# A change to a kernel

A Trainium2 kernel in Tile for eight cores. Each change is traced through the code before it is run; then its result is given, and at the end why.

## The inputs

From the reference program:

~~~python
kernel_name = 'mk_prb_d1_jaxref_r8_0d6f52'
_drawn_inputs = setup_float32
def setup_float32(seed: int=0):
    np.random.seed(seed)
    _w = jnp.asarray
    def _L0_attn_setup():
        import jax, jax.numpy as jnp
        import numpy as np
        DIM_IN, DIM_K, DIM_V, N_QUERY = (128, 128, 128, 8)
        def _kaiming_uniform(key, shape):
            fan_in = shape[-2] if len(shape) > 1 else shape[-1]
            gain = 1.0 / np.sqrt(3.0)
            bound = gain * np.sqrt(3.0 / fan_in)
            return jax.random.uniform(key, shape, jnp.float32, -bound, bound)
        key = jax.random.key(0)
        kx, kq, kk, kv, ko = jax.random.split(key, 5)
        x = jax.random.normal(kx, (4, 256, DIM_IN), dtype=jnp.float32)
        proj_q = _kaiming_uniform(kq, (N_QUERY, DIM_IN, DIM_K))
        proj_k = _kaiming_uniform(kk, (DIM_IN, DIM_K))
        proj_v = _kaiming_uniform(kv, (DIM_IN, DIM_V))
        proj_o = _kaiming_uniform(ko, (N_QUERY, DIM_IN, DIM_V))
        return {'x': x, 'proj_q': proj_q, 'proj_k': proj_k, 'proj_v': proj_v, 'proj_o': proj_o}
    _L0_attn_in = _L0_attn_setup()
    def _L0_ffn_setup():
        import jax, jax.numpy as jnp
        import numpy as np
        A, M, H = (4, 128, 128)
        E, N = (8, 512)
        key = jax.random.key(0)
        kx, k1, k2 = jax.random.split(key, 3)
        x = jax.random.normal(kx, (A, M, H), dtype=jnp.float32)
        w1 = jax.random.normal(k1, (E, H, N), dtype=jnp.float32) * 0.02
        w2 = jax.random.normal(k2, (E, N, H), dtype=jnp.float32) * 0.02
        return {'x': x, 'w1': w1, 'w2': w2}
    _L0_ffn_in = _L0_ffn_setup()
    _d = {'L0_attn_x': _L0_attn_in['x'], 'L0_attn_proj_q': _L0_attn_in['proj_q'], 'L0_attn_proj_k': _L0_attn_in['proj_k'], 'L0_attn_proj_v': _L0_attn_in['proj_v'], 'L0_attn_proj_o': _L0_attn_in['proj_o'], 'L0_ffn_w1': _L0_ffn_in['w1'], 'L0_ffn_w2': _L0_ffn_in['w2']}
    _x0 = _d['L0_attn_x']
    _d['L0_attn_x'] = jax.random.normal(jax.random.fold_in(jax.random.key(0), 1), (8, 1024, 128), dtype=_x0.dtype)
    del _x0
    return _d
def setup_float32(seed=0):
    import zlib
    import numpy as np
    out = dict(_drawn_inputs(seed))
    spreads = {}
    factors = {}
    for name, (base, spread) in spreads.items():
        noise = np.random.default_rng([zlib.crc32(name.encode()), seed]).standard_normal(out[name].shape)
        drawn = base * np.exp(spread * noise) if base else spread * noise
        out[name] = jnp.asarray(drawn.astype(out[name].dtype))
    for name, factor in factors.items():
        out[name] = (out[name] * factor).astype(out[name].dtype)
    return out
def setup_inputs():
    return {k: jnp.asarray(v).astype(jnp.bfloat16) for k, v in setup_float32(0).items()}
~~~

## The kernel

This version passes the check below.

~~~python
from contextlib import ExitStack
import concourse.bass as bass
from concourse import mybir
from concourse.libnrt import PhysicalAddress, get_dma_mask_from_physical, logical_to_physical_core_id
from concourse.masks import make_identity
BF = mybir.dt.bfloat16
F32 = mybir.dt.float32
ACT = mybir.ActivationFunctionType
ALU = mybir.AluOpType
ET = mybir.EngineType
CORES = ("core_a", "core_b", "hbm")
NH = 8
NB = 8
CB = 2
NC = NB // CB
CQ = CB * 128
GROUP = [list(range(8))]
def input_shard_spec():
    return {
        "L0_attn_x": (CORES, None, None),
        "L0_ffn_w1": (CORES, None, None),
        "L0_ffn_w2": (CORES, None, None),
    }
def kernel(tc, ins, outs):
    nc = tc.nc
    x = ins["L0_attn_x"][0].rearrange("(p j) d -> p j d", j=NB)
    wq, wk = ins["L0_attn_proj_q"], ins["L0_attn_proj_k"]
    wv, wo = ins["L0_attn_proj_v"], ins["L0_attn_proj_o"]
    w1, w2 = ins["L0_ffn_w1"][0], ins["L0_ffn_w2"][0]
    out = outs[0][:, :, :].rearrange("r (p j) d -> p r (j d)", j=NB)
    with ExitStack() as ctx:
        const = ctx.enter_context(tc.sbuf_pool(name="const", bufs=1))
        ptp = ctx.enter_context(tc.sbuf_pool(name="ptp", bufs=4))
        small = ctx.enter_context(tc.sbuf_pool(name="small", bufs=4))
        ring = ctx.enter_context(tc.psum_pool(name="ring", bufs=3))
        accp = ctx.enter_context(tc.psum_pool(name="accp", bufs=2))
        def ctile(shape, dt, name):
            return const.tile(shape, dt, name=name)
        xt = ctile([128, NB, 128], BF, "xt")
        wk_t = ctile([128, 128], BF, "wk_t")
        wv_t = ctile([128, 128], BF, "wv_t")
        wo_t = ctile([128, 4, 2, 128], BF, "wo_t")
        wq_t = ctile([128, NH, 128], BF, "wq_t")
        w1_t = ctile([128, 512], BF, "w1_t")
        w2_t = ctile([128, 4, 128], BF, "w2_t")
        wor = wo[:, :, :].rearrange("(a two) d v -> a (two d) v", two=2).rearrange("a (p e) v -> p a e v", e=2)
        wqr = wq[:, :, :].rearrange("h d k -> d h k")
        nc.sync.dma_start(out=xt[:, 0:4], in_=x[:, 0:4])
        nc.scalar.dma_start(out=xt[:, 4:8], in_=x[:, 4:8])
        nc.sync.dma_start(out=wo_t[:], in_=wor)
        nc.scalar.dma_start(out=wv_t[:], in_=wv[:, :])
        nc.scalar.preload_act_table_set("natural_log_exp_and_others")
        nc.sync.dma_start(out=wk_t[:], in_=wk[:, :])
        nc.sync.dma_start(out=wq_t[:, 0:2], in_=wqr[:, 0:2])
        nc.sync.dma_start(out=wq_t[:, 2:8], in_=wqr[:, 2:8])
        nc.sync.dma_start(out=w1_t[:], in_=w1[:, :])
        nc.sync.dma_start(out=w2_t[:], in_=w2[:, :].rearrange("(c n) h -> n c h", n=128))
        warm = ctile([128, 512], BF, "warm")
        nc.vector.memset(warm[:], 0.0)
        eps_t = ctile([128, 1], F32, "eps_t")
        nc.vector.memset(eps_t[:], 1e-5)
        ident = ctile([128, 128], BF, "ident")
        make_identity(nc, ident[:])
        qv = ctile([128, NB, NH, 258], BF, "qv")
        nc.gpsimd.memset(qv[:, :, :, 256:257], 1.0)
        mean_w = ctile([128, 1], BF, "mean_w")
        nc.vector.memset(mean_w[:], 1.0 / 512)
        xn = ctile([128, NB, 128], BF, "xn")
        xnT = ctile([128, NB, 128], BF, "xnT")
        xnTf = xnT[:].rearrange("p j t -> p (j t)")
        kT = ctile([128, NB, 128], BF, "kT")
        xbar = ctile([128, 1], BF, "xbar")
        nkbar = ctile([128, 1], F32, "nkbar")
        yacc = ctile([128, NB, 128], F32, "yacc")
        yout = ctile([128, NB, 128], BF, "yout")
        every = ctile([128, NC, 8, CQ], BF, "every")
        woT = ctile([128, 1152], BF, "woT")
        bw = ctile([128, NH, 128], BF, "bw")
        ge = ctile([128, 128], BF, "ge")
        gall = ctile([128, 8, 128], BF, "gall")
        g_t = ctile([128, 128], BF, "g_t")
        def slot(dt=F32):
            return ring.tile([128, 1024], dt, name="slot", tag="slot")
        def flat(ap):
            return ap.rearrange("p a b -> p (a b)")
        cc = ctx.enter_context(tc.collective(replica_groups=GROUP, shared_outs=[gall[:], every[:]], sems=1 + NC))
        ctx.enter_context(tc.manual_schedule(engines={ET.PE, ET.Activation, ET.DVE, ET.SP}))
        st = ctile([128, NB, 6], F32, "st")
        mv = ctile([128, NB, 2], F32, "mv")
        lnv = ctile([128, NB], F32, "lnv")
        rstd = ctile([128, NB], F32, "rstd")
        def stats(js):
            for j in js:
                nc.vector.bn_stats(st[:, j], xt[:, j])
        def aggr(js):
            for j in js:
                nc.vector.bn_aggr(mv[:, j], st[:, j])
            sl = slice(js[0], js[-1] + 1)
            nc.scalar.activation(lnv[:, sl], mv[:, sl, 1], ACT.Ln, bias=eps_t[:])
            nc.scalar.activation(rstd[:, sl], lnv[:, sl], ACT.Exp, scale=-0.5)
        def apply(js):
            for j in js:
                nc.vector.tensor_scalar(xn[:, j], xt[:, j], mv[:, j, 0:1], rstd[:, j:j + 1],
                                        ALU.subtract, ALU.mult)
        def transposes(u):
            xps[u] = slot(BF)
            for i in range(4):
                nc.tensor.transpose(xps[u][:, i * 128:(i + 1) * 128], xn[:, 4 * u + i], ident[:])
        def evac_transposes(u):
            nc.vector.tensor_copy(xnTf[:, u * 512:(u + 1) * 512], xps[u][:, 0:512])
        xps = {}
        def wo_transposes(u):
            ps = slot(BF)
            if u == 0:
                nc.tensor.transpose(ps[:, 0:128], wv_t[:], ident[:])
            for i in range(4):
                nc.tensor.transpose(ps[:, 128 + i * 128:256 + i * 128], wo_t[:, 2 * u + i // 2, i % 2], ident[:])
            if u == 0:
                nc.scalar.copy(woT[:, 0:640], ps[:, 0:640])
            else:
                nc.scalar.copy(woT[:, 640:1152], ps[:, 128:640])
        def bw_half(u):
            ps = slot()
            rhs = woT[:, 128 + u * 512:640 + u * 512].rearrange("v (a e p) -> v a p e", a=2, e=2)
            nc.tensor.matmul(ps[:, 0:512], woT[:, 0:128], rhs, start=True, stop=True)
            nc.scalar.copy(flat(bw[:, 4 * u:4 * u + 4]), ps[:, 0:512])
        ps = slot()
        for i in range(7):
            nc.tensor.matmul(ps[:, 0:512], warm[:, 0:128], warm[:], start=True, stop=True)
        stats(range(0, 4))
        aggr(range(0, 4))
        stats(range(4, 8))
        wo_transposes(0)
        apply(range(0, 4))
        bw_half(0)
        transposes(0)
        aggr(range(4, 8))
        evac_transposes(0)
        kps = accp.tile([128, 512], F32, name="acc", tag="acc")
        for j in range(4):
            nc.tensor.matmul(kps[:, 0:1], xn[:, j], mean_w[:], start=(j == 0), stop=(j == 3))
        nc.vector.tensor_copy(xbar[:], kps[:, 0:1])
        nc.tensor.matmul(kps[:, 1:2], wk_t[:], xbar[:], start=True, stop=True)
        nc.vector.tensor_scalar(nkbar[:], kps[:, 1:2], -1.0, None, ALU.mult)
        items = []
        def k_item(u):
            def fill(ps):
                if u == 1:
                    transposes(1)
                    evac_transposes(1)
                nc.tensor.matmul(ps[:, 0:512], wk_t[:], xnTf[:, u * 512:(u + 1) * 512], start=True, stop=True)
            def evac(ps):
                nc.scalar.activation(flat(kT[:, 4 * u:4 * u + 4]), ps[:, 0:512], ACT.Identity, bias=nkbar[:])
                if u == 0:
                    apply(range(4, 8))
            items.append((fill, evac, None))
        def p_item(h, u, eng):
            def fill(ps):
                nc.tensor.matmul(ps[:, 0:512], wq_t[:, h], xnTf[:, u * 512:(u + 1) * 512], start=True, stop=True)
                for i in range(4):
                    nc.tensor.matmul(ps[:, 512 + i * 128:640 + i * 128], xnT[:, 4 * u + i], bw[:, h],
                                     start=True, stop=True)
            def evac(ps):
                dst = qv[:, 4 * u:4 * u + 4, h, 0:256].rearrange("p j (t d) -> p t j d", t=2)
                src = ps[:].rearrange("p (t j d) -> p t j d", t=2, j=4)
                if eng == "a":
                    nc.scalar.copy(dst, src)
                else:
                    nc.vector.tensor_copy(dst, src)
            items.append((fill, evac, None))
        accs = {}
        def s_item(h, c, s):
            state = {}
            def fill(ps):
                for i in range(4):
                    nc.tensor.matmul(ps[:, i * CQ:(i + 1) * CQ], kT[:, s * 4 + i], qv[:, c * CB:(c + 1) * CB, h, 0:128],
                                     start=True, stop=True)
            def evac(ps):
                state["pt"] = pt = ptp.tile([128, 4, CQ], BF, name="pt", tag="pt")
                nc.scalar.activation(flat(pt[:]), ps[:], ACT.Exp)
            def post():
                pt = state["pt"]
                if s == 0:
                    accs[h, c] = accp.tile([128, 512], F32, name="acc", tag="acc")
                acc = accs[h, c]
                for i in range(4):
                    kb = s * 4 + i
                    for qb in range(CB):
                        nc.tensor.matmul(acc[:, qb * 129:(qb + 1) * 129], pt[:, i, qb * 128:(qb + 1) * 128],
                                         qv[:, kb, h, 128:257], start=(kb == 0 and qb == 0),
                                         stop=(kb == NB - 1 and qb == CB - 1), skip_group_check=True)
                if s == 1:
                    finish(h, c)
            items.append((fill, evac, post))
        def ffn_item():
            def fill(ps):
                for j in range(NB):
                    nc.tensor.matmul(ps[:, j * 128:(j + 1) * 128], xnT[:, j], g_t[:], start=True, stop=True)
            def evac(ps):
                nc.vector.tensor_tensor(flat(yacc[:, 0:CB]), ps[:, 0:CQ], flat(yacc[:, 0:CB]), ALU.add)
                nc.vector.tensor_tensor(flat(yacc[:, CB:NB]), ps[:, CQ:1024], flat(xt[:, CB:NB]), ALU.add)
            items.append((fill, evac, None))
        def finish(h, c):
            acc = accs.pop((h, c))
            rl = small.tile([128, CB], F32, name="rl", tag="rl")
            a = acc[:, 0:CB * 129].rearrange("p (j d) -> p j d", j=CB)
            nc.vector.reciprocal(rl[:], a[:, :, 128])
            for i in range(CB):
                b = c * CB + i
                prev = xt[:, b] if c == 0 and h == 0 else yacc[:, b]
                nc.vector.scalar_tensor_tensor(yout[:, b] if h == NH - 1 else yacc[:, b],
                                               a[:, i, 0:128], rl[:, i:i + 1], prev, ALU.mult, ALU.add)
            if h == NH - 1:
                gather(c)
        def ffn_weights():
            w1T = ctile([128, 4, 128], BF, "w1T")
            ps = slot(BF)
            for c in range(4):
                nc.tensor.transpose(ps[:, c * 128:(c + 1) * 128], w1_t[:, c * 128:(c + 1) * 128], ident[:])
            nc.vector.tensor_copy(flat(w1T[:]), ps[:, 0:512])
            def second():
                ps = slot()
                for c in range(4):
                    nc.tensor.matmul(ps[:, 0:128], w1T[:, c], w2_t[:, c], start=(c == 0), stop=(c == 3))
                nc.vector.tensor_copy(ge[:], ps[:, 0:128])
                inc = cc.remote_dma_broadcast_einops(gall[:], ge[:], remote_sem=cc.sems[0], repeat="R p f -> S p R f")
                cc.wait_inc(cc.sems[0], inc, acquire=[gall[:]])
                gs = ctile([128, 4, 128], F32, "gs")
                nc.gpsimd.tensor_tensor(gs[:], gall[:, 0:4], gall[:, 4:8], ALU.add)
                nc.gpsimd.tensor_tensor(gs[:, 0:2], gs[:, 0:2], gs[:, 2:4], ALU.add)
                nc.gpsimd.tensor_tensor(g_t[:], gs[:, 0], gs[:, 1], ALU.add)
            return second
        def gather(c):
            mine = flat(yout[:, c * CB:(c + 1) * CB])
            cols = slice(c * CQ, (c + 1) * CQ)
            nc.sync.dma_start(out=out[:, 0, cols], in_=mine)
            for arm in tc.SwitchCoreId([ET.Pool, ET.SP], n=256):
                rank = arm.logical % 8
                phys = [logical_to_physical_core_id(arm.logical - rank + r, arm.node_id_4) for r in range(8)]
                root = [p for p in range(128) if physical(p, arm.node_id_4) == arm.logical - rank][0]
                masks = {}
                for r in range(1, 8):
                    p = [p for p in range(128) if physical(p, arm.node_id_4) == arm.logical - rank + r][0]
                    masks[r] = get_dma_mask_from_physical(p, root)
                if rank == 0:
                    total = sum(bin(m).count("1") for m in masks.values())
                    cc.wait_inc(cc.sems[1 + c], total, acquire=[every[:, c]])
                    nc.sync.dma_start(out=out[:, 1:8, cols], in_=every[:, c, 1:8])
                else:
                    pa = PhysicalAddress.from_phys(root, node_id=arm.node_id_4)
                    cc.remote_dma(every[:, c, rank], mine, remote_sem=cc.sems[1 + c],
                                  pid=pa.pnc, routing_id=pa.rid, dma_engine_mask=masks[rank])
        def physical(p, node):
            from concourse.libnrt import physical_to_logical_core_id
            return physical_to_logical_core_id(p, node)
        k_item(0)
        p_item(0, 0, "a")
        p_item(1, 0, "v")
        p_item(2, 0, "a")
        k_item(1)
        s_item(0, 0, 0)
        p_item(0, 1, "v")
        s_item(0, 0, 1)
        p_item(1, 1, "v")
        for h in range(1, NH):
            s_item(h, 0, 0)
            if h + 2 < NH:
                p_item(h + 2, 0, "v")
            s_item(h, 0, 1)
            if h + 1 < NH:
                p_item(h + 1, 1, "a" if h % 2 else "v")
            if h == NH - 2:
                ffn_item()
        for c in range(1, NC):
            for h in range(NH):
                s_item(h, c, 0)
                s_item(h, c, 1)
        D = 2
        n = len(items)
        for i in range(n + D):
            if i < n:
                fill, evac, _ = items[i]
                ps = slot()
                fill(ps)
                evac(ps)
            if i >= D and items[i - D][2]:
                items[i - D][2]()
            if i == 2:
                wo_transposes(1)
            if i == 3:
                bw_half(1)
            if i == 10:
                second = ffn_weights()
            if i == 12:
                second()
~~~

## The check

Each version is built for the chip and then run in the instruction-level simulator with its race detector on. The run must end, and the outputs must be finite and agree with the reference within bounds. A version can fail by a data race, a semaphore race, a deadlock, NaN or inf, wrong values, a read of memory that it has not written, or a refusal by the build. The simulator fills memory that was never written with NaN and refuses most reads of bytes that still belong to an earlier tile. Tile gives a tile its slot at its first write; tiles of one tag take their slots in the order in which the code first writes them, while other ready work may be reordered; a deadlock over slots is found when the kernel is built.

## Change 1, to the kernel above

~~~diff
--- before.py
+++ after.py
@@ -14,6 +14,9 @@
 CB = 2
 NC = NB // CB
 CQ = CB * 128
+SHIFT = 50.0
+LIMIT = 110.0 ** 2
+AX = mybir.AxisListType.X
 GROUP = [list(range(8))]
 def input_shard_spec():
     return {
@@ -51,8 +54,8 @@
         nc.scalar.dma_start(out=wv_t[:], in_=wv[:, :])
         nc.scalar.preload_act_table_set("natural_log_exp_and_others")
         nc.sync.dma_start(out=wk_t[:], in_=wk[:, :])
-        nc.sync.dma_start(out=wq_t[:, 0:2], in_=wqr[:, 0:2])
-        nc.sync.dma_start(out=wq_t[:, 2:8], in_=wqr[:, 2:8])
+        nc.sync.dma_start(out=wq_t[:, 0:4], in_=wqr[:, 0:4])
+        nc.sync.dma_start(out=wq_t[:, 4:8], in_=wqr[:, 4:8])
         nc.sync.dma_start(out=w1_t[:], in_=w1[:, :])
         nc.sync.dma_start(out=w2_t[:], in_=w2[:, :].rearrange("(c n) h -> n c h", n=128))
         warm = ctile([128, 512], BF, "warm")
@@ -61,14 +64,21 @@
         nc.vector.memset(eps_t[:], 1e-5)
         ident = ctile([128, 128], BF, "ident")
         make_identity(nc, ident[:])
-        qv = ctile([128, NB, NH, 258], BF, "qv")
-        nc.gpsimd.memset(qv[:, :, :, 256:257], 1.0)
+        va = ctile([128, NB, NH, 130], BF, "va")
+        nc.gpsimd.memset(va[:, :, :, 128:129], 1.0)
+        ones = ctile([128, 1], BF, "ones")
+        nc.vector.memset(ones[:], 1.0)
         mean_w = ctile([128, 1], BF, "mean_w")
         nc.vector.memset(mean_w[:], 1.0 / 512)
         xn = ctile([128, NB, 128], BF, "xn")
         xnT = ctile([128, NB, 128], BF, "xnT")
         xnTf = xnT[:].rearrange("p j t -> p (j t)")
         kT = ctile([128, NB, 128], BF, "kT")
+        qT = ctile([128, NH, 1024], BF, "qT")
+        sq = ctile([128, NH, 1024], BF, "sq")
+        sqk = ctile([128, 1024], BF, "sqk")
+        alpha = ctile([128, 1], F32, "alpha")
+        good = ctile([128, 1], mybir.dt.int32, "good")
         xbar = ctile([128, 1], BF, "xbar")
         nkbar = ctile([128, 1], F32, "nkbar")
         yacc = ctile([128, NB, 128], F32, "yacc")
@@ -143,41 +153,72 @@
         nc.tensor.matmul(kps[:, 1:2], wk_t[:], xbar[:], start=True, stop=True)
         nc.vector.tensor_scalar(nkbar[:], kps[:, 1:2], -1.0, None, ALU.mult)
         items = []
-        def k_item(u):
+        def evac_to(eng, dst, src):
+            if eng == "a":
+                nc.scalar.copy(dst, src)
+            else:
+                nc.vector.tensor_copy(dst, src)
+        def keys(u):
+            ps = accp.tile([128, 512], F32, name="acc", tag="acc")
+            nc.tensor.matmul(ps[:], wk_t[:], xnTf[:, u * 512:(u + 1) * 512], start=True, stop=True)
+            nc.scalar.activation(flat(kT[:, 4 * u:4 * u + 4]), ps[:], ACT.Identity, bias=nkbar[:])
+        def q_first(u, eng):
+            ps = slot()
+            for i in range(4):
+                nc.tensor.matmul(ps[:, i * CQ:(i + 1) * CQ], wq_t[:, 4 * u + i], xnTf[:, 0:CQ], start=True, stop=True)
+            evac_to(eng, qT[:, 4 * u:4 * u + 4, 0:CQ], ps[:].rearrange("p (h q) -> p h q", h=4))
+        def q_item(h, eng):
             def fill(ps):
-                if u == 1:
-                    transposes(1)
-                    evac_transposes(1)
-                nc.tensor.matmul(ps[:, 0:512], wk_t[:], xnTf[:, u * 512:(u + 1) * 512], start=True, stop=True)
+                nc.tensor.matmul(ps[:, 0:512], wq_t[:, h], xnTf[:, CQ:CQ + 512], start=True, stop=True)
+                nc.tensor.matmul(ps[:, 512:768], wq_t[:, h], xnTf[:, CQ + 512:1024], start=True, stop=True)
             def evac(ps):
-                nc.scalar.activation(flat(kT[:, 4 * u:4 * u + 4]), ps[:, 0:512], ACT.Identity, bias=nkbar[:])
-                if u == 0:
-                    apply(range(4, 8))
+                evac_to(eng, qT[:, h, CQ:1024], ps[:, 0:768])
+                nc.gpsimd.tensor_tensor(sq[:, h, CQ:1024], qT[:, h, CQ:1024], qT[:, h, CQ:1024], ALU.mult)
             items.append((fill, evac, None))
-        def p_item(h, u, eng):
+        def v_item(j, eng):
             def fill(ps):
-                nc.tensor.matmul(ps[:, 0:512], wq_t[:, h], xnTf[:, u * 512:(u + 1) * 512], start=True, stop=True)
-                for i in range(4):
-                    nc.tensor.matmul(ps[:, 512 + i * 128:640 + i * 128], xnT[:, 4 * u + i], bw[:, h],
+                for u in range(2):
+                    nc.tensor.matmul(ps[:, u * 512:(u + 1) * 512], xnT[:, j], flat(bw[:, 4 * u:4 * u + 4]),
                                      start=True, stop=True)
             def evac(ps):
-                dst = qv[:, 4 * u:4 * u + 4, h, 0:256].rearrange("p j (t d) -> p t j d", t=2)
-                src = ps[:].rearrange("p (t j d) -> p t j d", t=2, j=4)
-                if eng == "a":
-                    nc.scalar.copy(dst, src)
-                else:
-                    nc.vector.tensor_copy(dst, src)
+                evac_to(eng, va[:, j, :, 0:128], ps[:].rearrange("p (h d) -> p h d", h=NH))
             items.append((fill, evac, None))
+        def run(item):
+            ps = slot()
+            item[0](ps)
+            item[1](ps)
+        nm = ctile([128, 2], BF, "nm")
+        nmax = ctile([128, 2, 2], F32, "nmax")
+        def bound(step, blocks, ps):
+            n = len(blocks)
+            for i, b in enumerate(blocks):
+                nc.tensor.matmul(ps[:, i:i + 1], b, ones[:], start=True, stop=True)
+            nk = 8 if step == 0 else 0
+            nc.vector.reduce_max(nm[:, 0:1], ps[:, nk:n], axis=AX)
+            if nk:
+                nc.vector.reduce_max(nm[:, 1:2], ps[:, 0:nk], axis=AX)
+            for k in range(2 if nk else 1):
+                nc.tensor.matmul(ps[:, 128 + k * 128:256 + k * 128], nm[:, k:k + 1].to_broadcast([128, 128]), ident[:],
+                                 start=True, stop=True)
+            m = 2 if nk else 1
+            nc.vector.reduce_max(nmax[:, step, 0:m], ps[:, 128:128 + m * 128].rearrange("p (k t) -> p k t", k=m),
+                                 axis=AX)
+            nc.vector.tensor_scalar(alpha[:] if nk else good[:], nmax[:, step, 0:1], nmax[:, 0, 1:2], LIMIT,
+                                    ALU.mult, ALU.is_le)
+            if not nk:
+                nc.vector.tensor_scalar(good[:], good[:], alpha[:], None, ALU.mult)
+        def square(dst, src):
+            nc.vector.tensor_tensor(dst, src, src, ALU.mult)
         accs = {}
         def s_item(h, c, s):
             state = {}
             def fill(ps):
                 for i in range(4):
-                    nc.tensor.matmul(ps[:, i * CQ:(i + 1) * CQ], kT[:, s * 4 + i], qv[:, c * CB:(c + 1) * CB, h, 0:128],
+                    nc.tensor.matmul(ps[:, i * CQ:(i + 1) * CQ], kT[:, s * 4 + i], qT[:, h, c * CQ:(c + 1) * CQ],
                                      start=True, stop=True)
             def evac(ps):
                 state["pt"] = pt = ptp.tile([128, 4, CQ], BF, name="pt", tag="pt")
-                nc.scalar.activation(flat(pt[:]), ps[:], ACT.Exp)
+                nc.scalar.activation(flat(pt[:]), ps[:], ACT.Exp, bias=-SHIFT, scale=alpha[:] if c == 0 else 1.0)
             def post():
                 pt = state["pt"]
                 if s == 0:
@@ -187,19 +228,51 @@
                     kb = s * 4 + i
                     for qb in range(CB):
                         nc.tensor.matmul(acc[:, qb * 129:(qb + 1) * 129], pt[:, i, qb * 128:(qb + 1) * 128],
-                                         qv[:, kb, h, 128:257], start=(kb == 0 and qb == 0),
+                                         va[:, kb, h, 0:129], start=(kb == 0 and qb == 0),
                                          stop=(kb == NB - 1 and qb == CB - 1), skip_group_check=True)
                 if s == 1:
                     finish(h, c)
             items.append((fill, evac, post))
+        def ffn_fill(ps):
+            for j in range(NB):
+                nc.tensor.matmul(ps[:, j * 128:(j + 1) * 128], xnT[:, j], g_t[:], start=True, stop=True)
         def ffn_item():
-            def fill(ps):
-                for j in range(NB):
-                    nc.tensor.matmul(ps[:, j * 128:(j + 1) * 128], xnT[:, j], g_t[:], start=True, stop=True)
             def evac(ps):
                 nc.vector.tensor_tensor(flat(yacc[:, 0:CB]), ps[:, 0:CQ], flat(yacc[:, 0:CB]), ALU.add)
                 nc.vector.tensor_tensor(flat(yacc[:, CB:NB]), ps[:, CQ:1024], flat(xt[:, CB:NB]), ALU.add)
-            items.append((fill, evac, None))
+            items.append((ffn_fill, evac, None))
+        def bound_item():
+            def fill(ps):
+                bound(1, [sq[:, h, q * 128:(q + 1) * 128] for h in range(NH) for q in range(CB, NB)], ps)
+            items.append((fill, lambda ps: None, None))
+        def slow_path():
+            ps = slot()
+            ffn_fill(ps)
+            nc.vector.tensor_tensor(flat(yacc[:]), ps[:], flat(xt[:]), ALU.add)
+            m = ctile([128, 1], F32, "slow_m")
+            r = ctile([128, 1], F32, "slow_r")
+            pb = ctile([128, NB, 128], BF, "slow_p")
+            pT = ctile([128, NB, 128], BF, "slow_pT")
+            for h in range(NH):
+                for b in range(NB):
+                    ps = slot()
+                    for u in range(2):
+                        nc.tensor.matmul(ps[:, u * 512:(u + 1) * 512], qT[:, h, b * 128:(b + 1) * 128],
+                                         flat(kT[:, 4 * u:4 * u + 4]), start=True, stop=True)
+                    nc.vector.reduce_max(m[:], ps[:], axis=AX, negate=True)
+                    nc.scalar.activation(flat(pb[:]), ps[:], ACT.Exp, bias=m[:])
+                    pp = slot(BF)
+                    for kb in range(NB):
+                        nc.tensor.transpose(pp[:, kb * 128:(kb + 1) * 128], pb[:, kb], ident[:])
+                    nc.vector.tensor_copy(flat(pT[:]), pp[:])
+                    acc = accp.tile([128, 512], F32, name="acc", tag="acc")
+                    for kb in range(NB):
+                        nc.tensor.matmul(acc[:, 0:129], pT[:, kb], va[:, kb, h, 0:129],
+                                         start=(kb == 0), stop=(kb == NB - 1))
+                    nc.vector.reciprocal(r[:], acc[:, 128:129])
+                    nc.vector.scalar_tensor_tensor(yacc[:, b], acc[:, 0:128], r[:], yacc[:, b], ALU.mult, ALU.add)
+            nc.vector.memset(kT[:], 0.0)
+            nc.vector.memset(va[:, :, :, 0:128], 0.0)
         def finish(h, c):
             acc = accs.pop((h, c))
             rl = small.tile([128, CB], F32, name="rl", tag="rl")
@@ -253,24 +326,47 @@
         def physical(p, node):
             from concourse.libnrt import physical_to_logical_core_id
             return physical_to_logical_core_id(p, node)
-        k_item(0)
-        p_item(0, 0, "a")
-        p_item(1, 0, "v")
-        p_item(2, 0, "a")
-        k_item(1)
+        keys(0)
+        apply(range(4, 8))
+        q_first(0, "a")
+        wo_transposes(1)
+        bw_half(1)
+        v_item(0, "a")
+        run(items.pop())
+        q_first(1, "a")
+        transposes(1)
+        evac_transposes(1)
+        square(sq[:, 0:4, 0:CQ], qT[:, 0:4, 0:CQ])
+        keys(1)
+        v_item(1, "v")
+        run(items.pop())
+        square(sq[:, 4:8, 0:CQ], qT[:, 4:8, 0:CQ])
+        square(sqk[:], flat(kT[:]))
+        v_item(2, "a")
+        run(items.pop())
+        bound(0, [sqk[:, i * 128:(i + 1) * 128] for i in range(8)]
+              + [sq[:, h, q * 128:(q + 1) * 128] for h in range(NH) for q in range(CB)],
+              accp.tile([128, 512], F32, name="acc", tag="acc"))
         s_item(0, 0, 0)
-        p_item(0, 1, "v")
+        v_item(3, "v")
+        v_item(4, "a")
+        s_item(1, 0, 0)
+        v_item(5, "v")
+        v_item(6, "a")
         s_item(0, 0, 1)
-        p_item(1, 1, "v")
-        for h in range(1, NH):
+        v_item(7, "v")
+        s_item(1, 0, 1)
+        for h in range(2, NH):
             s_item(h, 0, 0)
-            if h + 2 < NH:
-                p_item(h + 2, 0, "v")
+            if h < 6:
+                q_item(2 * h - 4, "v")
             s_item(h, 0, 1)
-            if h + 1 < NH:
-                p_item(h + 1, 1, "a" if h % 2 else "v")
-            if h == NH - 2:
+            if h < 6:
+                q_item(2 * h - 3, "v")
+            if h == 6:
                 ffn_item()
+                bound_item()
+        check_at = len(items) - 1
         for c in range(1, NC):
             for h in range(NH):
                 s_item(h, c, 0)
@@ -283,12 +379,12 @@
                 ps = slot()
                 fill(ps)
                 evac(ps)
+            if i == check_at:
+                ok = nc.values_load(good[0:1, 0:1], engines=[ET.PE, ET.Activation, ET.DVE], min_val=0, max_val=1)
+                with tc.If(ok == 0, preferred_fallthrough_block=False):
+                    slow_path()
             if i >= D and items[i - D][2]:
                 items[i - D][2]()
-            if i == 2:
-                wo_transposes(1)
-            if i == 3:
-                bw_half(1)
             if i == 10:
                 second = ffn_weights()
             if i == 12:
~~~

### Trace

1. Hunks in the diff's order.
 - Constants SHIFT=50, LIMIT=12100 and AX are added.
 - The `wq_t` load splits at head 4.
 - `qv` becomes `va` [128,8,8,130] plus `qT`, `sq` [128,8,1024]; `sqk`, `ones`, `alpha`, `good` are new.
 - `k_item`/`p_item` become `keys` (tag acc), `q_first`, `q_item`, `v_item`, `run`, `bound`, `square`.
 - `s_item` reads `qT`; its Exp takes bias -50 and, for c=0, scale `alpha`. Its post reads `va`.
 - `ffn_fill`, `bound_item`, `slow_path` are added.
 - The prologue and item order are rewritten. A `values_load` and `tc.If` come at `check_at`; the `i == 2` and `i == 3` hooks go.

2. Are all `wq_t` heads loaded before use? Slices 0:4 and 4:8 cover eight heads. `q_first(0)` reads 0..3, `q_first(1)` reads 4..7, and Tile orders each matmul behind its load. Closed.

3. Space. `qv` took 8·8·258·2 = 33024 bytes. `va` takes 16640, `qT` and `sq` 16384 each, `sqk` 2048, and the slow tiles about 4 KiB. Growth is roughly 22 KiB over a const pool of well under 100 KiB. PSUM is unchanged: ring 3 × 2 banks, accp 2 × 1 bank, eight in all.

4. Who writes `qT`? `q_first(u)` puts head 4u+i in `ps[:, i*CQ:(i+1)*CQ]` and copies to `qT[:, 4u:4u+4, 0:CQ]`, so columns 0..255 of all heads are written. `q_item(h)` computes tokens 256..767 into `ps[:, 0:512]` and 768..1023 into `ps[:, 512:768]`, copied to `qT[:, h, 256:1024]`. The h loop calls 2h-4 and 2h-3 for h=2..5: 0,1 then 2,3 then 4,5 then 6,7. Every head is covered before any c=1 item.

5. Who writes `va`? `v_item(j)` multiplies `xnT[:, j]` by heads 0..3 and 4..7 of `bw`, giving 1024 columns as (h d), copied to `va[:, j, :, 0:128]`. `wo_transposes(1)` and `bw_half(1)` stand before `v_item(0)`, so all of `bw` exists. Column 128 has the Pool memset of 1.0; column 129 is never read, because posts read 0:129. Blocks 4..7 need the second half of `xnT`, whose `transposes(1)` and `evac_transposes(1)` come earlier. `apply(range(4, 8))` precedes those.

6. Item numbers: s(0,0,0)=0, v3=1, v4=2, s(1,0,0)=3, v5=4, v6=5, s(0,0,1)=6, v7=7, s(1,0,1)=8. The post of item 0 falls at i=2, after v3. The post of item 6 falls at i=8, after v7. So no `va` block is read before its writer in program order, and the PE reads get their semaphores from Tile.

7. Do the acc slots deadlock? The order is kps, keys(0), keys(1), bound(0), acc(0,0) at i=2, acc(1,0) at i=5. keys(1) needs kps free; its last reader is the `nkbar` instruction, issued earlier. acc(0,0) needs keys(1)'s slot, already read by ACT, and acc(1,0) needs bound's, already read by DVE. `finish(0,0)` is at i=8, `finish(1,0)` at i=10, and acc(2,0) starts at i=11 (item 9). At most two are open. At most a few `pt` tiles live at once, four allowed. No cycle.

8. `bound(0)`: blocks are 8 key blocks and 16 query blocks, columns 0..23. Each matmul is `sq` block transposed times `ones`, giving |q|² per token. Each has start and stop, so clearing the bits destroys no data, as the Trainium skill says on PSUM. `nm[:,0]` takes the max of 8..23, `nm[:,1]` of 0..7. The broadcast matmul gives out[m,n] = nm[n] on every partition; the max over n fills `nmax[:,0,0:2]`. The stationary operand has element step 0, partition still on dim 0, inside the FWL step range.

9. Can PE write columns 128..255 while DVE still reads 0..7 of the same bank? The k=0 matmul depends only on `nm[:,0]` as data. Tile serialises any same-bank pair of two engines within a tensor, so that matmul waits for the second `reduce_max`. Not a collision.

10. `bound(1)` reads 48 columns from `sq[:, h, 256:1024]`, written by Pool in each `q_item`, the last being item 24. `bound_item` is item 28; Tile gives the PE wait. Pool reads SBUF only. `good` is 0 or 1 in int32, then multiplied by `alpha`, the same fp32 arithmetic. Every operand here has a writer.

11. Does max into bf16 `nm`, or int32 out of a compare, offend the build? A maximum accumulates no rounding, and VectorE converts on output. `bias=-SHIFT` as a number: the Trainium skill's ScalarE page lists immediates for bias and scale, with pointers also allowed. The printed code uses a tile for eps, so whether this builder accepts any number is not shown.

12. Values. q and k elements have variance about 1/3, so |q|² averages 43 with maxima near 80. The product is about 6000, below 12100, so `alpha`=1 and `good`=1. Scores have deviation near 4; a row maximum near 12 becomes exp(-38), about 3e-17. Even exp(-75) is 3e-33, representable in bf16. The sum and its reciprocal stay finite, and the shift cancels. With the branch not taken, the formula is the old one.

13. The If. Items 9..24 are h=2..5, 25 and 26 h=6, 27 ffn, 28 bound, 29 and 30 h=7, so `check_at`=30. At that point acc(6,0) is finished (i=28) and acc(7,0) not yet begun, so `slow_path` can take accp slots. Ring tiles up to item 30 have their readers issued. Branch instructions run on PE, ACT and DVE only, which are the three engines given to `values_load`. How the builder combines If with `manual_schedule` is not printed.

14. If taken, `yacc` is rebuilt for all heads, then `kT` and `va` data are zeroed while the ones remain. The pending h=7 posts add 0 times a finite reciprocal. Consistent, and not executed for these inputs.

15. FFN and collective: `second()` at i=12 sets up `g_t`, read at item 27; finishes for h=0..5 at c=0 are done by i=25, so `yacc[:, 0:CB]` is written before the add. Gathers are unaltered. The `i == 2` and `i == 3` hooks took no wait with them that the prologue lacks.

16. No certain fault was found. The riskiest access is the read of `good` into three engines' registers ahead of a branch, closed by `bound_item` preceding `check_at` and by Tile's dependency. What remains is builder acceptance of the immediate bias and of the If. The forecast is a pass.

Verdict before the run: it passes the check (chance of passing: 73 in 100).

### Result

The version passed the check.

## Why change 1 passed

A near version deadlocked:

~~~text
concourse.bass_interp.DeadlockException: Deadlock detected!
Tile acc_763 (needed by I-733, BassTileConditionalBlock from kernel.py::386) is waiting for a slot of tag 'acc' (without tag= or offset=, a tile's tag is its name) of pool 'accp' (bufs=2); only 1 of that tag's slots is held (by acc_712), but this control-flow block can't start until as many are free as its body uses.
If the tiles on a line above must be live at the same time, raise bufs= for their tag or give some of them another tag.
Core 0, ins I-2415, InstMatmult from kernel.py::217 deadlocked waiting for instruction I-2412, InstMemset from kernel.py::274 to complete in instruction I-2415
[cut]
~~~

From that version to this one:

~~~diff
--- before.py
+++ after.py
@@ -350,21 +350,21 @@
         s_item(0, 0, 0)
         v_item(3, "v")
+        v_item(4, "a")
+        s_item(1, 0, 0)
+        v_item(5, "v")
+        v_item(6, "a")
         s_item(0, 0, 1)
-        v_item(4, "v")
-        v_item(5, "v")
-        s_item(1, 0, 0)
-        v_item(6, "a")
         v_item(7, "v")
         s_item(1, 0, 1)
         for h in range(2, NH):
             s_item(h, 0, 0)
-            q_item(h - 2, "v")
+            if h < 6:
+                q_item(2 * h - 4, "v")
             s_item(h, 0, 1)
-            if h < 4:
-                q_item(h + 4, "v")
+            if h < 6:
+                q_item(2 * h - 3, "v")
             if h == 6:
+                ffn_item()
                 bound_item()
-            if h == NH - 2:
-                ffn_item()
         check_at = len(items) - 1
         for c in range(1, NC):
@@ -380,10 +380,10 @@
                 fill(ps)
                 evac(ps)
-            if i >= D and items[i - D][2]:
-                items[i - D][2]()
             if i == check_at:
                 ok = nc.values_load(good[0:1, 0:1], engines=[ET.PE, ET.Activation, ET.DVE], min_val=0, max_val=1)
                 with tc.If(ok == 0, preferred_fallthrough_block=False):
                     slow_path()
+            if i >= D and items[i - D][2]:
+                items[i - D][2]()
             if i == 10:
                 second = ffn_weights()
~~~

The easiest break is the `tc.If` holding `slow_path()`, whose body takes tag `acc` of a pool with `bufs=2`. By the message, such a block cannot start until as many slots are free as its body uses; the message makes no exception for a branch that is not taken.

Here item 26 is the second half of head 6, so `finish(6, 0)` runs at i=28. Items 27 and 28 are `ffn_item()` and `bound_item()`, with no post. The branch stands at `check_at` = 30, and head 7 first takes `acc` at i=31. Both slots are free.

In the near version the items end: 28 `s_item(7, 0, 0)`, 29 `q_item(5, "v")`, 30 `s_item(7, 0, 1)`. At i=30 the post of item 28 ran before the branch and opened head 7's accumulator, likely `acc_712`. Its finish comes at i=32, behind the branch that waits for the slot: `acc_763`, "only 1 of that tag's slots is held".

By the code either difference alone would free the slots: item 28 has no post now, and the branch now precedes the post (each alone: not run).

The near order also put `bound_item()` at item 26, ahead of `q_item(5, "v")` at item 29, which writes `sq` for head 5. It also ran the post of `s_item(0, 0, 1)` at i=4, ahead of `v_item(6, "a")` and `v_item(7, "v")` at items 6 and 7, whose blocks of `va` that post reads. The message reports neither; here the last `q_item` is item 24, and that post comes at i=8, after item 7.

On a chip. No chip run of this version is shown, and a pass in the simulator leaves that open.

The trace in hindsight. The forecast was right. Step 13 decided it: it recounted `check_at` as 30, placed the finish of head 6 at i=28 and saw that head 7 had not begun. It did not state that the block needs its slots free even when the branch is not taken, nor that no post runs between `finish(6, 0)` and the branch, which is what keeps them so.

Step 16 named the read of `good` as the riskiest access, whereas the near run broke on `acc` slots. The pass settles the doubts of steps 11 and 13 for this builder: the immediate `bias=-SHIFT` and an If beside `manual_schedule` are accepted. Those two rested on unprinted builder behaviour. The taken arm of step 14 stays not run.

To carry over. When a conditional block that allocates from a small pool is put into a software-pipelined item loop, count which tiles of each of its tags are open at that trip, delayed posts included, and check that enough slots are free without anything issued after the block.
